# A change to a kernel

A Trainium2 kernel in Tile for eight cores. Each change is traced through the code before it is run; then its result is given, and at the end why.

## The inputs

From the reference program:

~~~python
kernel_name = 'mk_adj_preln_d2_adj_512_a17071'
~~~

The reference program's inputs, by name, type and shape, before any split over the cores:

~~~text
x: bfloat16 [32, 512, 512]
adj: bfloat16 [512, 512]
L0_gnn_Wq: bfloat16 [512, 512]
L0_gnn_bq: bfloat16 [512]
L0_gnn_Wk: bfloat16 [512, 512]
L0_gnn_bk: bfloat16 [512]
L0_gnn_Wv: bfloat16 [512, 512]
L0_gnn_bv: bfloat16 [512]
L1_gnn_weight: bfloat16 [512, 512]
L1_gnn_bias: bfloat16 [512]
~~~

## The kernel

This version passes the check below.

~~~python
from concourse import mybir
import concourse.bass as bass
from concourse import replica_groups as rg
from concourse.masks import make_identity
ACT = mybir.ActivationFunctionType
ALU = mybir.AluOpType
F32 = mybir.dt.float32
BF16 = mybir.dt.bfloat16
NB = 4
T = 4
D = 512
H = 8
HD = 64
VW = HD + 1
EPS = 1e-5
def input_shard_spec():
    return {"x": (("core_a", "core_b", "hbm"), None, None)}
def kernel(tc, ins, outs):
    nc = tc.nc
    out = outs[0]
    x = ins["x"]
    from contextlib import ExitStack
    with ExitStack() as st:
        const = st.enter_context(tc.tile_pool(name="const", bufs=1))
        work = st.enter_context(tc.tile_pool(name="work", bufs=2))
        small = st.enter_context(tc.tile_pool(name="small", bufs=4))
        psS = st.enter_context(tc.tile_pool(name="psS", bufs=2, space=bass.MemoryType.PSUM))
        psV = st.enter_context(tc.tile_pool(name="psV", bufs=1, space=bass.MemoryType.PSUM))
        psG = st.enter_context(tc.tile_pool(name="psG", bufs=3, space=bass.MemoryType.PSUM))
        xs = [const.tile([128, T, D], BF16, name=f"x{b}") for b in range(NB)]
        xv = [x[b].rearrange("(p i) d -> p i d", p=128) for b in range(NB)]
        wq = const.tile([128, 4, D], BF16, name="wq")
        wk = const.tile([128, 4, D], BF16, name="wk")
        wv = const.tile([128, 4, D], BF16, name="wv")
        wl = const.tile([128, 4, D], BF16, name="wl")
        adj = const.tile([128, T, D], BF16, name="adj")
        bqk = const.tile([128, 2, 4], BF16, name="bqk")
        bv = const.tile([128, D], BF16, name="bv")
        bl = const.tile([128, D], BF16, name="bl")
        wview = lambda k: ins[k].rearrange("(c p) o -> p c o", p=128)
        for i in range(T):
            eng = nc.sync if i % 2 == 0 else nc.scalar
            eng.dma_start(out=xs[0][:, i, :], in_=xv[0][:, i, :])
        nc.sync.dma_start(out=wq[:], in_=wview("L0_gnn_Wq"))
        nc.scalar.dma_start(out=wk[:], in_=wview("L0_gnn_Wk"))
        with nc.allow_non_contiguous_dma("per-partition biases"):
            nc.sync.dma_start(out=bqk[:, 0, :], in_=ins["L0_gnn_bq"].rearrange("(c p) -> p c", p=128))
            nc.sync.dma_start(out=bqk[:, 1, :], in_=ins["L0_gnn_bk"].rearrange("(c p) -> p c", p=128))
        nc.sync.dma_start(out=adj[:], in_=ins["adj"].rearrange("(p i) m -> p i m", p=128))
        nc.sync.dma_start(out=wv[:], in_=wview("L0_gnn_Wv"))
        nc.sync.dma_start(out=bv[:], in_=ins["L0_gnn_bv"][:].partition_broadcast(128))
        nc.sync.dma_start(out=xs[1][:], in_=xv[1])
        nc.sync.dma_start(out=wl[:], in_=wview("L1_gnn_weight"))
        nc.sync.dma_start(out=bl[:], in_=ins["L1_gnn_bias"][:].partition_broadcast(128))
        nc.sync.dma_start(out=xs[2][:], in_=xv[2])
        nc.sync.dma_start(out=xs[3][:], in_=xv[3])
        ident = const.tile([128, 128], BF16, name="ident")
        make_identity(nc, ident[:])
        mhalf = const.tile([128, 4], F32, name="mhalf")
        nc.gpsimd.memset(mhalf[:], -0.5)
        vaug = [const.tile([128, T, H, VW], BF16, name=f"vaug{k}") for k in range(2)]
        for k in range(2):
            nc.gpsimd.memset(vaug[k][:, :, :, HD:VW], 1.0)
        adjT = const.tile([128, T, D], BF16, name="adjT")
        maskT = const.tile([128, T, D], BF16, name="maskT")
        dis = const.tile([128, T], F32, name="dis")
        rcp_all = const.tile([128, NB, T, H], F32, name="rcp_all")
        def stats(src, i, mv):
            st6 = small.tile([128, 6], F32, name="st6", bufs=8)
            nc.vector.bn_stats(st6[:], src[:, i, :])
            nc.vector.bn_aggr(mv[:, i, :], st6[:])
        def rsqrt(mv, rstd, sl):
            ve = small.tile([128, T], F32, name="ve")
            n = sl.stop - sl.start
            nc.vector.tensor_scalar(ve[:, 0:n], mv[:, sl, 1], EPS, None, op0=ALU.add)
            nc.gpsimd.tensor_tensor(rstd[:, sl], ve[:, 0:n], mhalf[:, 0:n], op=ALU.pow)
        hTs, QTs, KTs, x2s = {}, {}, {}, {}
        xns, ln1s = {}, {}
        def ln1_stats(b, i):
            if i == 0:
                ln1s[b] = (small.tile([128, T, 2], F32, name="mv1"), small.tile([128, T], F32, name="rstd1"))
                xns[b] = work.tile([128, T, D], BF16, name="xn")
            stats(xs[b], i, ln1s[b][0])
        def ln1_rsqrt(b, i0, i1):
            rsqrt(*ln1s[b], slice(i0, i1))
        def ln1_apply(b, i):
            mv, rstd = ln1s[b]
            nc.vector.tensor_scalar(xns[b][:, i, :], xs[b][:, i, :], mv[:, i, 0:1], rstd[:, i:i + 1],
                                    op0=ALU.subtract, op1=ALU.mult)
        def transp(b, half):
            if half == 0:
                hTs[b] = work.tile([128, 4, D], BF16, name="hT")
            ps = psG.tile([128, 2, D], BF16, name="psg")
            for c in range(2):
                for i in range(T):
                    dt = 2 * half + c
                    nc.tensor.transpose(ps[:, c, i * 128:(i + 1) * 128], xns[b][:, i, dt * 128:(dt + 1) * 128], ident[:])
            nc.scalar.activation(hTs[b][:, 2 * half:2 * half + 2, :], ps[:], ACT.Relu)
        def proj_qk(b, p, which):
            dst = QTs if which == 0 else KTs
            if p == 0:
                dst[b] = work.tile([128, 4, D], BF16, name="QT" if which == 0 else "KT")
            w = wq if which == 0 else wk
            ps = psG.tile([128, D], F32, name="psg")
            for c in range(4):
                nc.tensor.matmul(ps[:], w[:, c, p * 128:(p + 1) * 128], hTs[b][:, c, :], start=c == 0, stop=c == 3)
            if which == 0 or p % 2 == 0:
                nc.scalar.activation(dst[b][:, p, :], ps[:], ACT.Identity, bias=bqk[:, which, p:p + 1])
            else:
                nc.vector.tensor_scalar(dst[b][:, p, :], ps[:], bqk[:, 1, p:p + 1], None, op0=ALU.add)
        def proj_v(b, j):
            ps = psG.tile([128, D], F32, name="psg")
            for c in range(4):
                nc.tensor.matmul(ps[:], hTs[b][:, c, j * 128:(j + 1) * 128], wv[:, c, :], start=c == 0, stop=c == 3)
            nc.scalar.copy(vaug[b % 2][:, j, :, 0:HD], ps[:].rearrange("p (h d) -> p h d", h=H))
        ws = {}
        def scores(b, p, g):
            if g == 0:
                ws[b, p] = work.tile([128, T, 2, D], BF16, name="w")
            w = ws[b, p]
            tiles = []
            for jj in range(2):
                j = 2 * g + jj
                ps = psS.tile([128, 2, D], F32, name="pss")
                for hh in range(2):
                    r = slice(64 * hh, 64 * hh + 64)
                    nc.tensor.matmul(ps[:, hh, :], KTs[b][r, p, j * 128:(j + 1) * 128], QTs[b][r, p, :], start=True, stop=True)
                tiles.append((j, ps))
            for j, ps in tiles:
                nc.scalar.activation(w[:, j, :, :], ps[:], ACT.Exp, scale=0.125)
        def masks(b, p, g):
            w = ws[b, p]
            for j in range(2 * g, 2 * g + 2):
                nc.vector.tensor_tensor(w[:, j, :, :], w[:, j, :, :],
                                        maskT[:, j, :].unsqueeze(1).to_broadcast([128, 2, D]), op=ALU.mult)
        def attend(b, p, half):
            if p == 0 and half == 0:
                x2s[b] = work.tile([128, T, D], BF16, name="x2", bufs=3)
            w = ws[b, p]
            ps = psV.tile([128, 2, 2, VW], F32, name="psv")
            for ii in range(2):
                i = 2 * half + ii
                for hh in range(2):
                    for j in range(T):
                        nc.tensor.matmul(ps[:, ii, hh, :], w[:, j, hh, i * 128:(i + 1) * 128],
                                         vaug[b % 2][:, j, 2 * p + hh, :], start=j == 0, stop=j == T - 1)
            rc = rcp_all[:, b, 2 * half:2 * half + 2, 2 * p:2 * p + 2]
            nc.vector.reciprocal(rc, ps[:, :, :, HD])
            o = x2s[b][:, 2 * half:2 * half + 2, p * 128:(p + 1) * 128].rearrange("p i (h d) -> p i h d", h=2)
            nc.vector.tensor_tensor(o, ps[:, :, :, 0:HD], rc.unsqueeze(3).to_broadcast([128, 2, 2, HD]), op=ALU.mult)
        xb1s, h2s, aTs = {}, {}, {}
        def resid1(b):
            xb1 = work.tile([128, T, D], BF16, name="xb1")
            nc.gpsimd.tensor_tensor(xb1[:], xs[b][:], bv[:].unsqueeze(1).to_broadcast([128, T, D]), op=ALU.add)
            xb1s[b] = xb1
        ln2s = {}
        def ln2_stats(b, i):
            if i == 0:
                ln2s[b] = (small.tile([128, T, 2], F32, name="mv2"), small.tile([128, T], F32, name="rstd2"),
                           small.tile([128, T], F32, name="nmr"))
                h2s[b] = work.tile([128, T, D], BF16, name="h2")
            x2 = x2s[b]
            nc.vector.tensor_tensor(x2[:, i, :], x2[:, i, :], xb1s[b][:, i, :], op=ALU.add)
            stats(x2, i, ln2s[b][0])
        def ln2_rsqrt(b, i0, i1):
            rsqrt(ln2s[b][0], ln2s[b][1], slice(i0, i1))
        def ln2_apply(b, i0, i1):
            mv, rstd, nmr = ln2s[b]
            sl = slice(i0, i1)
            nc.vector.scalar_tensor_tensor(nmr[:, sl], mv[:, sl, 0], -1.0, rstd[:, sl], op0=ALU.mult, op1=ALU.mult)
            for i in range(i0, i1):
                nc.scalar.activation(h2s[b][:, i, :], x2s[b][:, i, :], ACT.Relu, bias=nmr[:, i:i + 1], scale=rstd[:, i:i + 1])
        def ln2_bias(b):
            nc.gpsimd.tensor_tensor(x2s[b][:], x2s[b][:], bl[:].unsqueeze(1).to_broadcast([128, T, D]), op=ALU.add)
        def agg(b, c):
            if c == 0:
                aTs[b] = work.tile([128, 4, D], BF16, name="aT")
            ps = psG.tile([128, D], F32, name="psg")
            for m in range(T):
                nc.tensor.matmul(ps[:], h2s[b][:, m, c * 128:(c + 1) * 128], adjT[:, m, :], start=m == 0, stop=m == T - 1)
            nc.scalar.copy(aTs[b][:, c, :], ps[:])
        def agg_cols(b, i):
            if i == 0:
                aTs[b] = work.tile([128, 4, D], BF16, name="aT")
            ps = psG.tile([128, 4, 128], F32, name="psg")
            for c in range(4):
                for m in range(T):
                    nc.tensor.matmul(ps[:, c, :], h2s[b][:, m, c * 128:(c + 1) * 128], adjT[:, m, i * 128:(i + 1) * 128],
                                     start=m == 0, stop=m == T - 1)
            nc.scalar.copy(aTs[b][:, :, i * 128:(i + 1) * 128], ps[:])
        outs_sb = {}
        def outp(b, i):
            if i == 0:
                outs_sb[b] = work.tile([128, T, D], BF16, name="osb", bufs=2)
            ps = psG.tile([128, D], F32, name="psg")
            for c in range(4):
                nc.tensor.matmul(ps[:], aTs[b][:, c, i * 128:(i + 1) * 128], wl[:, c, :], start=c == 0, stop=c == 3)
            nc.vector.scalar_tensor_tensor(outs_sb[b][:, i, :], ps[:], dis[:, i:i + 1], x2s[b][:, i, :],
                                           op0=ALU.mult, op1=ALU.add)
        ov = out.rearrange("(r b) (p i) d -> b p r i d", r=8, p=128)
        recv_pool = st.enter_context(tc.tile_pool(name="recv", bufs=1))
        dram_pool = st.enter_context(tc.tile_pool(name="recvd", bufs=1, space=bass.MemoryType.DRAM))
        last = recv_pool.tile([128, 7, T, D], BF16, name="last")
        early = [dram_pool.tile([7, 128, T * D], BF16, name=f"early{b}") for b in range(NB - 1)]
        CH = 4
        cc = st.enter_context(tc.collective(replica_groups=[list(range(8))], sems=NB - 1 + CH,
                                            shared_outs=[last[:]] + [e[:] for e in early]))
        def send(b, piece=None):
            osb = outs_sb[b]
            if piece is None:
                sl = slice(0, T)
                sem = cc.sems[b]
            else:
                sl = slice(piece * T // CH, (piece + 1) * T // CH)
                sem = cc.sems[NB - 1 + piece]
            nc.sync.dma_start(out=ov[b][:, 0, sl, :], in_=osb[:, sl, :])
            for arm in tc.SwitchCoreId([mybir.EngineType.Pool, mybir.EngineType.SP], n=128):
                base = arm.logical - arm.logical % 8
                phys = [rg.logical_to_physical_core_id(base + r, arm.node_id_4) for r in range(8)]
                r = arm.logical % 8
                if r:
                    to = rg.CoreAddress.from_physical(phys[0])
                    mask = rg.get_dma_mask_from_physical(phys[r], phys[0])
                    if piece is None:
                        dst = early[b][r - 1]
                        src = osb[:].rearrange("p i d -> p (i d)")
                    else:
                        dst, src = last[:, r - 1, sl, :], osb[:, sl, :]
                    cc.remote_dma(dst, src, remote_sem=sem, pid=to.pnc, routing_id=to.rid, dma_engine_mask=mask)
                else:
                    total = sum(bin(rg.get_dma_mask_from_physical(phys[q], phys[0])).count("1") for q in range(1, 8))
                    got = early[b][:] if piece is None else last[:]
                    if b == 0:
                        cc.wait_entry_barrier(synchronizes=[got])
                    cc.wait_inc(sem, total, acquire=[got])
                    if piece is None:
                        dst = out.rearrange("(r b) (p i) d -> b r p (i d)", r=8, p=128)[b][1:8]
                        nc.sync.dma_start(out=dst, in_=got)
                    else:
                        nc.sync.dma_start(out=ov[b][:, 1:8, sl, :], in_=last[:, :, sl, :])
        deg = small.tile([128, T], F32, name="deg")
        pos = small.tile([128, T], F32, name="pos")
        def adj_transp(half):
            ps = psG.tile([128, 2, D], BF16, name="psg")
            cols = adj[:].rearrange("p i (q j) -> p i q j", j=T)
            for c in range(2):
                j = 2 * half + c
                for i in range(T):
                    nc.tensor.transpose(ps[:, c, i * 128:(i + 1) * 128], cols[:, i, :, j], ident[:])
            sl = slice(2 * half, 2 * half + 2)
            nc.scalar.copy(adjT[:, sl, :], ps[:])
            nc.vector.tensor_scalar(maskT[:, sl, :], adjT[:, sl, :], 0.0, None, op0=ALU.not_equal)
        def degrees():
            nc.vector.tensor_reduce(deg[:], adj[:], axis=mybir.AxisListType.X, op=ALU.add)
            nc.vector.tensor_scalar(pos[:], deg[:], 0.0, None, op0=ALU.is_gt)
            nc.vector.tensor_scalar(deg[:], deg[:], 1e-30, None, op0=ALU.max)
            nc.gpsimd.tensor_tensor(dis[:], deg[:], mhalf[:], op=ALU.pow)
        def adj_scale():
            nc.vector.tensor_tensor(dis[:], dis[:], pos[:], op=ALU.mult)
            for j in range(T):
                nc.vector.tensor_scalar(adjT[:, j, :], adjT[:, j, :], dis[:, j:j + 1], None, op0=ALU.mult)
        def p_pieces(b):
            qk = lambda p: [lambda: proj_qk(b, p, 0), lambda: proj_qk(b, p, 1)]
            tr = [lambda: transp(b, 0), lambda: transp(b, 1)]
            v = [lambda j=j: proj_v(b, j) for j in range(T)]
            if b == 0:
                return tr + qk(0) + v + qk(1) + qk(2) + qk(3)
            return tr + qk(0) + qk(1) + v + qk(2) + qk(3)
        def l_pieces(b):
            r = [lambda c=c: agg(b, c) for c in range(4)]
            return r + [lambda i=i: outp(b, i) for i in range(3)] + [lambda: (outp(b, 3), send(b))]
        def v_pieces(b):
            v = {s: [] for s in range(8)}
            if b == 0:
                v[0] += [lambda i=i: ln1_stats(1, i) for i in range(2)]
                v[1] += [lambda i=i: ln1_stats(1, i) for i in range(2, T)] + [lambda: ln1_rsqrt(1, 0, T)]
                v[2] += [lambda i=i: ln1_apply(1, i) for i in range(T)]
                v[3] += [degrees]
                v[6] += [adj_scale]
            else:
                v[1] += [lambda i=i: ln2_stats(b - 1, i) for i in range(2)] + [lambda: ln2_rsqrt(b - 1, 0, 2)]
                v[2] += [lambda i=i: ln2_stats(b - 1, i) for i in range(2, T)] + [lambda: ln2_rsqrt(b - 1, 2, T)]
                v[2] += [lambda: ln2_apply(b - 1, 0, 2)]
                v[3] += [lambda: ln2_apply(b - 1, 2, T), lambda: ln2_bias(b - 1)]
            if b + 2 < NB:
                v[4] += [lambda i=i: ln1_stats(b + 2, i) for i in range(2)]
                v[5] += [lambda i=i: ln1_stats(b + 2, i) for i in range(2, T)] + [lambda: ln1_rsqrt(b + 2, 0, T)]
                v[6] += [lambda i=i: ln1_apply(b + 2, i) for i in range(2)]
                v[7] += [lambda i=i: ln1_apply(b + 2, i) for i in range(2, T)]
            v[5] += [lambda: resid1(b)]
            return v
        ET = mybir.EngineType
        with tc.manual_schedule(engines={ET.PE, ET.DVE, ET.Activation, ET.Pool, ET.SP}):
            for i in range(3):
                ln1_stats(0, i)
                ln1_rsqrt(0, i, i + 1)
            ln1_apply(0, 0)
            ln1_stats(0, 3)
            ln1_rsqrt(0, 3, 4)
            for i in range(1, T):
                ln1_apply(0, i)
            first = p_pieces(0)
            for f in first[:4]:
                f()
            adj_transp(0)
            adj_transp(1)
            lag = []
            for b in range(NB):
                P = p_pieces(b + 1) if b + 1 < NB else []
                L = l_pieces(b - 1) if b > 0 else []
                late = []
                if b == 0:
                    q = first[4:] + P
                    plan = [q[3 * s:3 * s + 3] for s in range(8)]
                elif b < NB - 1:
                    plan = [P[0:3], P[3:6], P[6:9], P[9:12], P[12:13] + L[0:2], P[13:14] + L[2:4], L[4:6], L[6:8]]
                else:
                    plan = [[], [], [], [None, None] + L[0:1], L[1:3], L[3:5], L[5:6], L[6:7]]
                    late = L[7:8]
                V = v_pieces(b)
                for s in range(8):
                    p, g = s // 2, s % 2
                    scores(b, p, g)
                    for f in plan[s][:2]:
                        f and f()
                    for f in V[s]:
                        f()
                    masks(b, p, g)
                    for f in plan[s][2:]:
                        f()
                    lag.append((b, p, g))
                    if len(lag) > 2:
                        attend(*lag.pop(0))
            for f in late:
                f()
            for half in range(2):
                b = NB - 1
                attend(b, 3, half)
                for i in range(2 * half, 2 * half + 2):
                    ln2_stats(b, i)
                ln2_rsqrt(b, 2 * half, 2 * half + 2)
            for half in range(2):
                ln2_apply(b, 2 * half, 2 * half + 2)
            ln2_bias(b)
            agg_cols(b, 0)
            for i in range(1, T):
                agg_cols(b, i)
                outp(b, i - 1)
                send(b, i - 1)
            outp(b, T - 1)
            send(b, T - 1)
~~~

## The check

Each version is built for the chip and then run in the instruction-level simulator with its race detector on. The run must end, and the outputs must be finite and agree with the reference within bounds. A version can fail by a data race, a semaphore race, a deadlock, NaN or inf, wrong values, a read of memory that it has not written, or a refusal by the build. The simulator fills memory that was never written with NaN and refuses most reads of bytes that still belong to an earlier tile. Tile gives a tile its slot at its first write; tiles of one tag take their slots in the order in which the code first writes them, while other ready work may be reordered; a deadlock over slots is found when the kernel is built.

## Change 1, to the kernel above

~~~diff
--- before.py
+++ after.py
@@ -198,21 +198,19 @@
             nc.vector.scalar_tensor_tensor(outs_sb[b][:, i, :], ps[:], dis[:, i:i + 1], x2s[b][:, i, :],
                                            op0=ALU.mult, op1=ALU.add)
         ov = out.rearrange("(r b) (p i) d -> b p r i d", r=8, p=128)
+        ovr = out.rearrange("(r b) (p i) d -> b r p i d", r=8, p=128)
         recv_pool = st.enter_context(tc.tile_pool(name="recv", bufs=1))
         dram_pool = st.enter_context(tc.tile_pool(name="recvd", bufs=1, space=bass.MemoryType.DRAM))
         last = recv_pool.tile([128, 7, T, D], BF16, name="last")
-        early = [dram_pool.tile([7, 128, T * D], BF16, name=f"early{b}") for b in range(NB - 1)]
-        CH = 4
-        cc = st.enter_context(tc.collective(replica_groups=[list(range(8))], sems=NB - 1 + CH,
+        early = [dram_pool.tile([7, 128, T, D], BF16, name=f"early{b}") for b in range(NB - 1)]
+        PIECES = [1, 1, 2, 4]
+        cc = st.enter_context(tc.collective(replica_groups=[list(range(8))], sems=sum(PIECES),
                                             shared_outs=[last[:]] + [e[:] for e in early]))
-        def send(b, piece=None):
+        def send(b, piece):
             osb = outs_sb[b]
-            if piece is None:
-                sl = slice(0, T)
-                sem = cc.sems[b]
-            else:
-                sl = slice(piece * T // CH, (piece + 1) * T // CH)
-                sem = cc.sems[NB - 1 + piece]
+            n = T // PIECES[b]
+            sl = slice(piece * n, (piece + 1) * n)
+            sem = cc.sems[sum(PIECES[:b]) + piece]
             nc.sync.dma_start(out=ov[b][:, 0, sl, :], in_=osb[:, sl, :])
             for arm in tc.SwitchCoreId([mybir.EngineType.Pool, mybir.EngineType.SP], n=128):
                 base = arm.logical - arm.logical % 8
@@ -221,23 +219,18 @@
                 if r:
                     to = rg.CoreAddress.from_physical(phys[0])
                     mask = rg.get_dma_mask_from_physical(phys[r], phys[0])
-                    if piece is None:
-                        dst = early[b][r - 1]
-                        src = osb[:].rearrange("p i d -> p (i d)")
-                    else:
-                        dst, src = last[:, r - 1, sl, :], osb[:, sl, :]
-                    cc.remote_dma(dst, src, remote_sem=sem, pid=to.pnc, routing_id=to.rid, dma_engine_mask=mask)
+                    dst = last[:, r - 1, sl, :] if b == NB - 1 else early[b][r - 1][:, sl, :]
+                    cc.remote_dma(dst, osb[:, sl, :], remote_sem=sem, pid=to.pnc, routing_id=to.rid, dma_engine_mask=mask)
                 else:
                     total = sum(bin(rg.get_dma_mask_from_physical(phys[q], phys[0])).count("1") for q in range(1, 8))
-                    got = early[b][:] if piece is None else last[:]
-                    if b == 0:
+                    got = last[:] if b == NB - 1 else early[b][:]
+                    if piece == 0 and b == 0:
                         cc.wait_entry_barrier(synchronizes=[got])
                     cc.wait_inc(sem, total, acquire=[got])
-                    if piece is None:
-                        dst = out.rearrange("(r b) (p i) d -> b r p (i d)", r=8, p=128)[b][1:8]
-                        nc.sync.dma_start(out=dst, in_=got)
+                    if b == NB - 1:
+                        nc.sync.dma_start(out=ov[b][:, 1:8, sl, :], in_=last[:, :, sl, :])
                     else:
-                        nc.sync.dma_start(out=ov[b][:, 1:8, sl, :], in_=last[:, :, sl, :])
+                        nc.sync.dma_start(out=ovr[b][1:8, :, sl, :], in_=early[b][:, :, sl, :])
         deg = small.tile([128, T], F32, name="deg")
         pos = small.tile([128, T], F32, name="pos")
         def adj_transp(half):
@@ -259,6 +252,7 @@
             nc.vector.tensor_tensor(dis[:], dis[:], pos[:], op=ALU.mult)
             for j in range(T):
                 nc.vector.tensor_scalar(adjT[:, j, :], adjT[:, j, :], dis[:, j:j + 1], None, op0=ALU.mult)
+        NS = 8 * NB
         def p_pieces(b):
             qk = lambda p: [lambda: proj_qk(b, p, 0), lambda: proj_qk(b, p, 1)]
             tr = [lambda: transp(b, 0), lambda: transp(b, 1)]
@@ -268,27 +262,49 @@
             return tr + qk(0) + qk(1) + v + qk(2) + qk(3)
         def l_pieces(b):
             r = [lambda c=c: agg(b, c) for c in range(4)]
-            return r + [lambda i=i: outp(b, i) for i in range(3)] + [lambda: (outp(b, 3), send(b))]
-        def v_pieces(b):
-            v = {s: [] for s in range(8)}
+            if b == NB - 2:
+                return r + [lambda: outp(b, 0), lambda: (outp(b, 1), send(b, 0)),
+                            lambda: outp(b, 2), lambda: (outp(b, 3), send(b, 1))]
+            return r + [lambda i=i: outp(b, i) for i in range(3)] + [lambda: (outp(b, 3), send(b, 0))]
+        P = [p_pieces(b) for b in range(NB)]
+        L = [l_pieces(b) for b in range(NB - 1)]
+        def due(b):
             if b == 0:
-                v[0] += [lambda i=i: ln1_stats(1, i) for i in range(2)]
-                v[1] += [lambda i=i: ln1_stats(1, i) for i in range(2, T)] + [lambda: ln1_rsqrt(1, 0, T)]
-                v[2] += [lambda i=i: ln1_apply(1, i) for i in range(T)]
-                v[3] += [degrees]
-                v[6] += [adj_scale]
+                d = [1, 1, 2, 2, 2, 2, 4, 4, 6, 6]
             else:
-                v[1] += [lambda i=i: ln2_stats(b - 1, i) for i in range(2)] + [lambda: ln2_rsqrt(b - 1, 0, 2)]
-                v[2] += [lambda i=i: ln2_stats(b - 1, i) for i in range(2, T)] + [lambda: ln2_rsqrt(b - 1, 2, T)]
-                v[2] += [lambda: ln2_apply(b - 1, 0, 2)]
-                v[3] += [lambda: ln2_apply(b - 1, 2, T), lambda: ln2_bias(b - 1)]
-            if b + 2 < NB:
-                v[4] += [lambda i=i: ln1_stats(b + 2, i) for i in range(2)]
-                v[5] += [lambda i=i: ln1_stats(b + 2, i) for i in range(2, T)] + [lambda: ln1_rsqrt(b + 2, 0, T)]
-                v[6] += [lambda i=i: ln1_apply(b + 2, i) for i in range(2)]
-                v[7] += [lambda i=i: ln1_apply(b + 2, i) for i in range(2, T)]
-            v[5] += [lambda: resid1(b)]
-            return v
+                d = [0, 0, 0, 0, 2, 2, 2, 2, 2, 2, 4, 4, 6, 6]
+            return [(f, 8 * b + k) for f, k in zip(P[b][4:] if b == 0 else P[b], d)]
+        lag = [[(f, NS) for f in L[b]] for b in range(NB - 1)]
+        d2, d3 = due(2), due(3)
+        fill = due(0) + due(1) + d2[:6] + lag[0] + d2[6:]
+        fill += d3[:6] + lag[1][:6] + d3[6:10] + lag[1][6:] + d3[10:]
+        plan, done = [], 0
+        for k in range(NS - 4):
+            upto = max([len(fill) * (k + 1) // (NS - 4)] + [n + 1 for n, (f, d) in enumerate(fill) if d <= k + 1])
+            plan.append([f for f, d in fill[done:upto]])
+            done = upto
+        plan += [L[2][0:2], L[2][2:4], L[2][4:5], L[2][5:6]]
+        V = {k: [] for k in range(NS)}
+        def put_ln1(b, k, step):
+            for n in range(2):
+                V[k + n * step] += [lambda i=i: ln1_stats(b, i) for i in range(2 * n, 2 * n + 2)]
+            V[k + step] += [lambda: ln1_rsqrt(b, 0, T)]
+            for n in range(2):
+                V[k + (1 + n) * step + 1 - n] += [lambda i=i: ln1_apply(b, i) for i in range(2 * n, 2 * n + 2)]
+        def put_ln2(b, k):
+            V[k + 1] += [lambda i=i: ln2_stats(b, i) for i in range(2)] + [lambda: ln2_rsqrt(b, 0, 2)]
+            V[k + 2] += [lambda i=i: ln2_stats(b, i) for i in range(2, T)] + [lambda: ln2_rsqrt(b, 2, T)]
+            V[k + 2] += [lambda: ln2_apply(b, 0, 2)]
+            V[k + 3] += [lambda: ln2_apply(b, 2, T), lambda: ln2_bias(b)]
+        put_ln1(1, 0, 1)
+        V[5] += [degrees]
+        V[7] += [adj_scale]
+        put_ln1(2, 4, 2)
+        put_ln1(3, 13, 1)
+        for b in range(NB - 1):
+            put_ln2(b, 8 * b + 8)
+        for b in range(NB):
+            V[8 * b + 5] += [lambda b=b: resid1(b)]
         ET = mybir.EngineType
         with tc.manual_schedule(engines={ET.PE, ET.DVE, ET.Activation, ET.Pool, ET.SP}):
             for i in range(3):
@@ -299,46 +315,31 @@
             ln1_rsqrt(0, 3, 4)
             for i in range(1, T):
                 ln1_apply(0, i)
-            first = p_pieces(0)
-            for f in first[:4]:
+            for f in P[0][:4]:
                 f()
             adj_transp(0)
             adj_transp(1)
-            lag = []
-            for b in range(NB):
-                P = p_pieces(b + 1) if b + 1 < NB else []
-                L = l_pieces(b - 1) if b > 0 else []
-                late = []
-                if b == 0:
-                    q = first[4:] + P
-                    plan = [q[3 * s:3 * s + 3] for s in range(8)]
-                elif b < NB - 1:
-                    plan = [P[0:3], P[3:6], P[6:9], P[9:12], P[12:13] + L[0:2], P[13:14] + L[2:4], L[4:6], L[6:8]]
-                else:
-                    plan = [[], [], [], [None, None] + L[0:1], L[1:3], L[3:5], L[5:6], L[6:7]]
-                    late = L[7:8]
-                V = v_pieces(b)
-                for s in range(8):
-                    p, g = s // 2, s % 2
-                    scores(b, p, g)
-                    for f in plan[s][:2]:
-                        f and f()
-                    for f in V[s]:
-                        f()
-                    masks(b, p, g)
-                    for f in plan[s][2:]:
-                        f()
-                    lag.append((b, p, g))
-                    if len(lag) > 2:
-                        attend(*lag.pop(0))
-            for f in late:
-                f()
+            for k in range(NS):
+                sl = (k // 8, k % 8 // 2, k % 2)
+                scores(*sl)
+                for f in plan[k][:2]:
+                    f()
+                for f in V[k]:
+                    f()
+                masks(*sl)
+                for f in plan[k][2:]:
+                    f()
+                if k >= 2:
+                    attend((k - 2) // 8, k % 8 // 2 - 1 & 3, k % 2)
+            b = NB - 1
             for half in range(2):
-                b = NB - 1
                 attend(b, 3, half)
                 for i in range(2 * half, 2 * half + 2):
                     ln2_stats(b, i)
                 ln2_rsqrt(b, 2 * half, 2 * half + 2)
+                if half == 0:
+                    for f in L[2][6:]:
+                        f()
             for half in range(2):
                 ln2_apply(b, 2 * half, 2 * half + 2)
             ln2_bias(b)
~~~

### Trace

1. The diff in order.
- `ovr` is a new view of `out`. `early[b]` becomes `[7, 128, T, D]`, with the same bytes.
- `PIECES = [1, 1, 2, 4]`; `sems` goes from 7 to `sum(PIECES)` = 8. `send` now always takes a piece, and batch 2 goes in two.
- Remote destination, acquire and copy-out now depend on `b == NB - 1`.
- `l_pieces(2)` sends twice; `due`, `fill` and `plan` replace the per-batch plans.
- `put_ln1` and `put_ln2` replace `v_pieces`; `degrees` moves to 5 and `adj_scale` to 7.
- The main loop runs over 32 slots with computed `attend` arguments; `L[2][6:]` runs after half 0 of the tail.

2. Semaphores. `cc.sems[sum(PIECES[:b]) + piece]` gives 0 for batch 0, 1 for batch 1, 2 and 3 for batch 2, and 4 to 7 for batch 3. That is eight distinct indices, each with one sender call per core and one `wait_inc(sem, total, ...)` on the root. Can increments of one piece meet another's wait? No index repeats, so each count belongs to one piece.

3. Shapes. For batch 2, `n` = 2, so `sl` is 0:2 then 2:4. The remote destination `early[2][r - 1][:, sl, :]` is [128, 2, 512], as is `osb[:, sl, :]`. The copy-out is `ovr[2][1:8, :, sl, :]`, [7, 128, 2, 512], against an equal source; `i d` is contiguous, so it folds to three dimensions. `(p i)` with p=128 gives i=4, matching `ov`. For batches 0 and 1, `sl` is everything, the same bytes as before. Both sides are bf16 DRAM or SBUF, legal for DMA.

4. Does piece 1 of batch 2 arrive over bytes that the root is still reading for piece 0? Piece 0 covers elements p*2048 to p*2048+1023 of each block, piece 1 the next 1024. The read names only `early[b][:, :, sl, :]`, so the bytes are disjoint. Each read follows the wait on its own semaphore, whose full total means that all seven peers' data landed; the Trainium skill says a DMA's completion semaphore is strongly ordered after its data. The second `acquire=[got]` names the whole tile, which can only add local ordering. `wait_entry_barrier` still runs once, at batch 0, the first send issued.

5. Fill length: 10 + 14 + 14 + 14 + 8 + 8 = 68 over 28 slots. Starts: batch 1 at 10, `d2[:6]` at 24, `lag[0]` at 30, `d2[6:]` at 38, `d3[:6]` at 46, `lag[1][:6]` at 52, `d3[6:10]` at 58, `lag[1][6:]` at 62, `d3[10:]` at 64.

6. First trips. k=0: upto 2 (v0, v1). k=1: proportional 4, but dues of 2 reach index 5, so upto 6: v2, v3 and both p=1 projections. `scores(0,1,0)` and `attend(0,0,0)` at k=2 therefore find their inputs. k=3: upto 9, covering the p=2 pair (6, 7). k=4: upto 12, covering the p=3 pair and `transp(1,*)`. `put_ln1(1, 0, 1)` puts stats at 0 and 1, rsqrt at 1 after the second stats, and both applies at 2; so `xn` exists before `transp`.

7. Middle trips. Batch 1's first four (10 to 13) are due 8; k=5 gives 14. Its v pieces (14 to 17) finish by k=7, before attend at 10. Batch 2: `transp` at 24 and 25 falls at k=10; `put_ln1(2, 4, 2)` applies at 7 and 8. Its Q and K at 26 and 27 are done by k=11, before 16. v2 and v3 (38, 39) come at k=16, before attend at 18; the p=1 pair (40, 41) is out by k=17 (upto 43).

8. Last trips. Batch 3: `put_ln1(3, 13, 1)` has stats at 13 and 14 and applies at 15; `transp` at k=19 (upto 48). Q and K follow at k=20, before 24. Its last v pieces and p=1 pair reach index 61; k=25 gives 63, before `scores` at 26. k=27 gives 68, so nothing is dropped.

9. Can `proj_v(b)` overwrite `vaug[b % 2]` before batch b−2 has been attended? `attend` for batch 0 ends at k=9; v0 of batch 2, index 28, comes at k=11 (k=10 gives 26, k=11 gives 29). Batch 1's attends end at k=17; batch 3's v0, index 50, comes at k=20. Each overwrite stands later in the code, and Tile tracks that write-after-read.

10. Attend arguments. `k % 8 // 2 - 1 & 3` parses as `(k % 8 // 2 - 1) & 3`. k=2: (0, 0, 0). k=8: (0, 3, 0). k=9: (0, 3, 1). k=31: (3, 2, 1). The tail adds (3, 3, 0) and (3, 3, 1). All 32 occur once, two slots behind scores, so two `w` slots suffice: the pair at k=4 needs the pair-0 reader at k=3.

11. `ln2`. V[9] runs before the `attend(0,3,1)` of its slot; does it read unfinished x2? It handles only i=0 and 1, completed by `attend(0,3,0)` at k=8; i=2 and 3 wait until V[10]. `xb1` was made at V[5]. Applies at V[10] and V[11] precede `agg(0, 0)`, index 30, at k=12. Batch 1: ln2 through V[19], `agg` from k=21. Batch 2: ln2 at 25 to 27, `agg` at 28.

12. `adj_scale` at V[7] follows `degrees` at V[5], precedes all aggregation at k=12 onward, and `maskT` was taken earlier.

13. Slots on in-order queues. x2(3) first writes at k=26, and x2(0)'s last reader, `outp(0,3)`, index 37, is at k=15. osb(2) starts at k=30, after `send(0)` at k=15; osb(3) starts after `send(1)`, index 63, at k=26. aT(2) starts at 28 after outp(0); aT(3) starts in the tail after outp(1). h2(3) follows agg(1), and xn(3) follows `transp(1)`. QT(2) at k=11 follows scores(0), which ended at 7. No tag needs a reader that stands later in the code.

14. Does an early `send(2, 0)` at k=31 hang the root? Root waits on Pool or SP depend only on peers' sends, and no peer waits on the root after the entry barrier. Peers reach the same send from their own inputs.

15. Closures: `put_ln1`, `put_ln2` and `l_pieces` capture their own parameter b, and `resid1` binds `b=b`. The tail's `b = NB - 1` precedes its loops, and `L[2][6:]` supplies outp 2, outp 3 and `send(2, 1)`.

16. Weighing: the riskiest new access is the second remote write into `early[2]` while the root copies the first half. It is closed by the disjoint `sl` and the separate semaphore from `sum(PIECES[:b]) + piece`. No fault was found; the remaining uncertainty is how the builder treats the strided DRAM remote destination. The forecast is a pass.

Verdict before the run: it passes the check (chance of passing: 87 in 100).

### Result

The version passed the check.

## Why change 1 passed

A near version read memory that it had not written, or went out of bounds:

~~~text
concourse.bass_interp.WorkerFailure: Worker process crashed during simulation: 1 (exit code 1), 2 (exit code 1), 3 (exit code 1), 4 (exit code 1), 5 (exit code 1), 6 (exit code 1), 7 (exit code 1), 8 (exit code 1)
Worker 1 raised RuntimeError: Attempt to read data for sbuf tensor KT_230 (id: 42) accessed memory that's uninitialized
(The other workers' errors are in this exception's `raised`, and on stderr.)
~~~

From that version to this one:

~~~diff
--- before.py
+++ after.py
@@ -269,8 +269,19 @@
         P = [p_pieces(b) for b in range(NB)]
         L = [l_pieces(b) for b in range(NB - 1)]
-        fill = P[0][4:] + P[1] + P[2][:6] + L[0] + P[2][6:]
-        fill += P[3][:6] + L[1][:6] + P[3][6:10] + L[1][6:] + P[3][10:]
-        NF = len(fill)
-        plan = [fill[NF * k // 28:NF * (k + 1) // 28] for k in range(28)]
+        def due(b):
+            if b == 0:
+                d = [1, 1, 2, 2, 2, 2, 4, 4, 6, 6]
+            else:
+                d = [0, 0, 0, 0, 2, 2, 2, 2, 2, 2, 4, 4, 6, 6]
+            return [(f, 8 * b + k) for f, k in zip(P[b][4:] if b == 0 else P[b], d)]
+        lag = [[(f, NS) for f in L[b]] for b in range(NB - 1)]
+        d2, d3 = due(2), due(3)
+        fill = due(0) + due(1) + d2[:6] + lag[0] + d2[6:]
+        fill += d3[:6] + lag[1][:6] + d3[6:10] + lag[1][6:] + d3[10:]
+        plan, done = [], 0
+        for k in range(NS - 4):
+            upto = max([len(fill) * (k + 1) // (NS - 4)] + [n + 1 for n, (f, d) in enumerate(fill) if d <= k + 1])
+            plan.append([f for f, d in fill[done:upto]])
+            done = upto
         plan += [L[2][0:2], L[2][2:4], L[2][4:5], L[2][5:6]]
         V = {k: [] for k in range(NS)}
~~~

The place most easily broken is slot k=1 of the new `plan`. In slot k=2, `scores(0, 1, 0)` is issued before anything in `plan[2]`. It reads `KTs[0]` and `QTs[0]` at p=1, so both p=1 projections (indices 4 and 5 of `fill`) must be out by k=1. The even share there is 68 * 2 // 28 = 4, two short. The `max` with the due dates lifts `upto` to 6, because both entries carry d = 2 and `d <= k + 1` holds.

The near version sliced `fill` evenly: `plan[1]` held indices 2 and 3, and `plan[2]` held 4 to 6. The p=1 columns of KT were then read before the projection that stands later in the code. That fits "sbuf tensor KT_230 ... accessed memory that's uninitialized". The message names no instruction, but by the recount below `scores(0, 1, 0)` is the only read of KT in that version that stands before its projection, `proj_qk(0, 1, 1)`.

Recounted over all 28 slots, the due dates raise the share only at k=1. The deciding rule, from the code and the message, is that a read placed before its producer in the code does not get what the producer writes (here it got unwritten bytes); Tile cannot make it wait for a later write.

In the kernel before the change, `plan = [q[3 * s:3 * s + 3] for s in range(8)]` put six pieces out by slot 1.

On a chip. No chip run of this version is shown, and a pass in the simulator leaves that open.

The trace in hindsight. The forecast was right, and step 6 decided it.

Step 7, "Its v pieces (14 to 17) finish by k=7": they are 16 to 19, and 19 comes at k=8. "v2 and v3 (38, 39)" are v0 and v1; "p=1 pair (40, 41)" is 28, 29. Step 8, "p=1 pair reach index 61": it is 50, 51, out by k=21. Step 9, "index 28" for v0 is 38, at k=16; "index 50" is 58, at k=24. Its conclusion still holds. Step 14, "Root waits on Pool or SP": `cc.wait_inc` by default executes nothing and holds no engine; later accesses to `got` wait.

The pass settles step 16's doubt about the strided remote destination for build and simulator.

To carry over. When hand-placed pieces are redistributed by an even split, compute for each slot how many are out before its consumer is issued, the earliest slots first, where a proportional share is most easily short.
